# A change to a kernel

A Trainium2 kernel in raw Bass. Each change is traced through the code before it is run; then its result is given, and at the end why.

## The inputs

The reference program's inputs, by name, type and shape:

~~~text
x: float32 [128, 64, 256]
itok_B_0_7: int32 [128]
itok_B_34_63: int32 [128]
fside_Bx16xSxS_0: float32 [128, 16, 64, 64]
condB_safetyscore: float32 [128]
itok_B_0_2: int32 [128]
mask_Bx1xSxS_bk0: bool [128, 1, 64, 64]
L0_cond_Wi: float32 [8, 256, 1024]
L0_cond_bi: float32 [8, 1024]
L0_cond_Wo: float32 [8, 1024, 256]
L0_cond_bo: float32 [8, 256]
L0_cond_gamma: float32 [8, 256]
L0_cond_beta: float32 [8, 256]
L1_cond_W_ada: float32 [256, 512]
L1_cond_b_ada: float32 [512]
L1_cond_Wq: float32 [256, 256]
L1_cond_bq: float32 [256]
L1_cond_Wk: float32 [256, 256]
L1_cond_bk: float32 [256]
L1_cond_Wv: float32 [256, 256]
L1_cond_bv: float32 [256]
L1_cond_Wo: float32 [256, 256]
L1_cond_bo: float32 [256]
L1_cond_W1: float32 [256, 1024]
L1_cond_b1: float32 [1024]
L1_cond_W2: float32 [1024, 256]
L1_cond_b2: float32 [256]
L1_cond_g2: float32 [256]
L1_cond_beta2: float32 [256]
L2_cond_U: float32 [256, 32]
L2_cond_V: float32 [256, 32]
L2_cond_safety_bias: float32 [256]
L2_cond_gate_w1: float32 [64, 256]
L2_cond_gate_b1: float32 [64]
L2_cond_gate_w2: float32 [1, 64]
L2_cond_gate_b2: float32 [1]
L2_cond_resp_w: float32 [256, 32]
L2_cond_resp_b: float32 [256]
L3_cond_w1_nr: float32 [256, 256]
L3_cond_b1_nr: float32 [256]
L3_cond_w2_nr: float32 [256, 256]
L3_cond_b2_nr: float32 [256]
L3_cond_w1_tsr: float32 [256, 256]
L3_cond_b1_tsr: float32 [256]
L3_cond_w2_tsr: float32 [256, 256]
L3_cond_b2_tsr: float32 [256]
L3_cond_w1_sr: float32 [256, 512]
L3_cond_b1_sr: float32 [512]
L3_cond_w2_sr: float32 [512, 256]
L3_cond_b2_sr: float32 [256]
L3_cond_w3_sr: float32 [256, 256]
L3_cond_b3_sr: float32 [256]
L3_cond_gamma: float32 [256]
L3_cond_beta: float32 [256]
~~~

## The kernel

This version passes the check below. Parts that the changes do not touch are left out, as marked.

~~~python
from contextlib import ExitStack
import numpy as np
import concourse.bass as bass
from concourse import mybir
F32 = mybir.dt.float32
F32R = mybir.dt.float32r
I32 = mybir.dt.int32
U8 = mybir.dt.uint8
ACT = mybir.ActivationFunctionType
ALU = mybir.AluOpType
X = mybir.AxisListType.X
P = 128
B, S, D = 128, 64, 256
E, FF = 8, 1024
NH, HD = 16, 16
R = 32
QS = 4
RING = 8
LEAD = 3
PAIRS = QS * S // P
TQ = QS * S
KC = D // P
FC = FF // P
NQ = B // QS
CLS = 4
A_TILES = NQ + E
# ... lines 27 to 33 stand in the diff
for _name, _w in (("ident", P), ("before", P), ("ones", P), ("slot", A_SLOTS), ("slot4", A_SLOTS),
                  ("quads", NQ), ("class", E), ("less", E * E), ("freq", 1), ("head", 2), ("sample", 1),
                  ("later", A_TILES), ("pick", 2 * A_TILES), ("tap", 1)):
    CONST[_name] = (_n, _n + _w)
    _n += _w
CONST_W = _n
COLS = {}
_n = 0
for _name, _w in (("L0_cond_bi", E * FC), ("L1_cond_bq", KC), ("L1_cond_bk", KC), ("L1_cond_b1", FC),
                  ("L1_cond_g2", KC), ("L1_cond_beta2", KC), ("L3_cond_b1_nr", KC), ("L3_cond_b1_tsr", KC),
                  ("L3_cond_b1_sr", 2 * KC), ("L3_cond_b2_sr", KC)):
    COLS[_name] = (_n, _n + _w)
    _n += _w
COLS_W = _n
ROWS_OF = {}
_n = 0
for _name, _w in (("L1_cond_bv", 1),
                  ("L1_cond_bo", 1), ("L1_cond_b2", 1), ("L2_cond_resp_b", 1), ("L2_cond_safety_bias", 1),
                  ("L3_cond_b2_nr", 1), ("L3_cond_b2_tsr", 1), ("L3_cond_b3_sr", 1), ("none", 1), ("L3_cond_gamma", 1),
                  ("L3_cond_beta", 1)):
    ROWS_OF[_name] = (_n, _n + _w)
# ... lines 55 to 59 left out
WC = (("L3_cond_w2_nr", KC, D), ("L3_cond_w2_tsr", KC, D), ("L3_cond_w3_sr", KC, D), ("L3_cond_w1_nr", KC, D),
      ("L3_cond_w1_tsr", KC, D), ("L3_cond_w1_sr", KC, 2 * D), ("L3_cond_w2_sr", 2 * KC, D))
STAGE = 2048
WB_COLS = sum(a * b for _, a, b in WB)
WC_COLS = sum(a * b for _, a, b in WC)
PIECE = WB_COLS // NQ
SLICE = WC_COLS // NQ
FIRST = ("L3_cond_w1_nr", "L3_cond_w1_tsr", "L3_cond_w1_sr")
LONG = 2
OUT_BIAS = ("L3_cond_b2_nr", "L3_cond_b2_tsr", "L3_cond_b3_sr")
HALF_TURN = float(np.nextafter(np.float32(np.pi), np.float32(0)))
TURN1 = 6.28125
TURN2 = float(np.float32(round((2 * np.pi - TURN1) * 2 ** 20) / 2 ** 20))
TURN3 = 2 * np.pi - TURN1 - TURN2
ROUNDER = 1.5 * 2 ** 23
def constants():
    c = np.zeros((P, CONST_W), np.float32)
    def put(name, a):
        c[:, CONST[name][0]:CONST[name][1]] = a
    i = np.arange(P)
    put("ident", np.eye(P))
# ... lines 81 to 87 stand in the diff
    put("freq", np.exp(np.arange(P, dtype=np.float32) * np.float32(-np.log(10000.0) / (P - 1)))[:, None])
    put("head", np.stack([(i // HD) % 2 == 0, (i // HD) % 2 == 1], 1))
    put("sample", (i - B)[:, None])
    step = np.arange(A_TILES)
    put("later", np.where(((i % R)[:, None] > step[None, :]) & (step < R), -1.0, 0.0))
    put("pick", np.concatenate([(i[:, None] == a * R + step[None, :]) & (step < R) for a in range(2)], 1))
    put("tap", ((i == 0) | (i == R))[:, None])
    return c
def build(nc, inp, const, out):
    ctx = ExitStack()
    with ctx:
        def sb(name, shape, dt=F32):
            return ctx.enter_context(nc.sbuf_tensor(name, shape, dt))
        def sem(name):
            return ctx.enter_context(nc.semaphore(name))
        x_rows = inp["x"]
        l0_out = nc.dram_tensor("l0_out", (QS + A_SLOTS, S, D), F32, kind="Internal").ap()
        l2_out = nc.dram_tensor("l2_out", (C_SLOTS, S, D), F32, kind="Internal").ap()
        emb_dram = nc.dram_tensor("emb_dram", (B, 2 * D), F32, kind="Internal").ap()
        cst = sb("cst", [P, CONST_W])
        idx = sb("idx", [P, 2], I32)
# ... lines 109 to 112 left out
        taps = sb("taps", [P, P], F32R)
        out_rows = sb("out_rows", [P, CLS - 1, D], F32R)
        warm = sb("warm", [P, 2])
        bk_head = sb("bk_head", [P, KC, 2])
        bq = sb("bq", [P, KC])
        def k(name):
            return cst[:, CONST[name][0]:CONST[name][1]]
        def col(name, j):
            c0 = COLS[name][0] + j
            return cols[:, c0:c0 + 1]
        def row(name, rep=PAIRS):
            r0 = ROWS_OF[name][0]
            return rows[:, r0:r0 + 1, :].to_broadcast([P, rep, D])
        ident = k("ident")
        onehot = sb("onehot", [P, 2, E])
        quads = sb("quads", [P, E])
        start = sb("start", [P, E])
        end = sb("end", [P, E])
        slot_e = sb("slot_e", [P, E])
        slot_of = sb("slot_of", [P, 1])
        start_i = sb("start_i", [1, 2, E], I32)
# ... lines 134 to 140 stand in the diff
        wb_hi = sb("wb_hi", [P, sum(a * b for _, a, b in WB)], F32R)
        wb_lo = sb("wb_lo", [P, sum(a * b for _, a, b in WB)], F32R)
        wc_hi = sb("wc_hi", [P, sum(a * b for _, a, b in WC)], F32R)
        wc_lo = sb("wc_lo", [P, sum(a * b for _, a, b in WC)], F32R)
        stage = sb("stage", [P, 2, STAGE])
        m_hi = sb("m_hi", [P, KC, D], F32R)
        m_lo = sb("m_lo", [P, KC, D], F32R)
        def views(parts, hi, lo):
            v, n = {}, 0
            for name, a, b in parts:
                v[name] = [t[:, n:n + a * b].rearrange("p (k n) -> p k n", k=a) for t in (hi, lo)]
                n += a * b
            return v
        w = {**views(WB, wb_hi, wb_lo), **views(WC, wc_hi, wc_lo)}
        wi = [t[:, 0:STAGE].rearrange("p (k n) -> p k n", k=KC) for t in (wc_hi, wc_lo)]
        wo = [t[:, STAGE:2 * STAGE].rearrange("p (k n) -> p k n", k=FC) for t in (wc_hi, wc_lo)]
        xin = sb("xin", [P, PAIRS, D])
        xb = sb("xb", [P, PAIRS, D])
        xh = sb("xh", [P, KC, TQ], F32R)
        xl = sb("xl", [P, KC, TQ], F32R)
        hid = sb("hid", [P, FC, TQ])
        hid_h = sb("hid_h", [P, FC, TQ], F32R)
        hid_l = sb("hid_l", [P, FC, TQ], F32R)
        res = sb("res", [P, PAIRS, D])
        stats = sb("stats", [P, PAIRS, 6])
        mv = sb("mv", [P, PAIRS, 2])
        vare = sb("vare", [P, PAIRS])
        rstd = sb("rstd", [P, PAIRS])
# ... lines 169 to 175 left out
        minus_half = sb("minus_half", [P, PAIRS])
        half = sb("half", [P, 1])
# ... lines 178 to 193 left out
        xn = part(PAIRS * D).rearrange("p (a d) -> p a d", a=PAIRS)
        x2 = part(PAIRS * D).rearrange("p (a d) -> p a d", a=PAIRS)
        x1 = res
        ctxn = xn
        ada = sb("ada", [P, PAIRS, 2 * D])
        xm = sb("xm", [P, PAIRS, D])
        mask8 = sb("mask8", [P, B // 2, S], U8)
        maskf = sb("maskf", [P, PAIRS, S])
        bias = stage[:, 0, :].rearrange("p (a n) -> p a n", a=PAIRS)
        att = stage[:, 1, :].rearrange("p (a n) -> p a n", a=PAIRS)
        amax = sb("amax", [P, PAIRS, NH])
        rsum = sb("rsum", [P, PAIRS, NH])
        ctx_h = sb("ctx_h", [P, KC, TQ], F32R)
        ctx_l = sb("ctx_l", [P, KC, TQ], F32R)
        ht = sb("ht", [P, KC, TQ])
        ht_h = sb("ht_h", [P, KC, TQ], F32R)
        ht_l = sb("ht_l", [P, KC, TQ], F32R)
        x2_h, x2_l = ht_h, ht_l
        pooled = sb("pooled", [P, KC, QS])
        gate1 = sb("gate1", [S, TQ])
        expz = sb("expz", [P, PAIRS])
# ... lines 215 to 221 stand in the diff
        over = hflat[:, 0:E * NQ].rearrange("p (e q) -> p e q", e=E)
        prior = hflat[:, 256:256 + E * E].rearrange("p (e f) -> p e f", e=E)
        placed = hflat[:, 320:320 + A_SLOTS]
        ended = yout[0:1, :, :].rearrange("p a d -> p (a d)")[:, 0:E * (A_TILES + 1)]
        last_f = yout[0:1, :, :].rearrange("p a d -> p (a d)")[:, E * (A_TILES + 1):(E + 1) * (A_TILES + 1)]
        srow = hflat[0:1, 512:512 + A_SLOTS]
        sempty = hflat[0:1, 704:704 + A_SLOTS]
        tstep = hflat[:, 1920:1920 + P].bitcast(I32)
        tf, tq, tr = (hflat[:, 896 + n * P:896 + (n + 1) * P] for n in range(3))
        ang = hflat[:, 1280:1408]
        turns = hflat[:, 1408:1664].rearrange("p (a n) -> p a n", a=2)
        wrap = hflat[:, 1664:1920].rearrange("p (a n) -> p a n", a=2)
        tp = maskf[:, :, :].rearrange("p a n -> p (a n)")
        turned_by = xb[:, 1, :].rearrange("p (a n) -> p a n", a=2)
        w_ada = ada
        piece = ada[:, :, :].rearrange("p a d -> p (a d)")[:, 0:PIECE]
        b_ada = ht[:, :, :].rearrange("p a d -> p (a d)")
        emb = ht[:, :, :].rearrange("p a d -> p (a d)")
        uv = sb("uv", [P, KC, 2 * R])
        uvt = xm[0:2 * R, 0, :]
        sel = sb("sel", [2 * R, 2, R], F32R)
# ... lines 243 to 248 left out
        cols_in = res[0:COLS_W, 0, 0:P]
        resp_in = res[:, 1, 0:KC * R].rearrange("p (c r) -> p c r", c=KC)
        resp_t = gate1[0:R, :]
        gs = sb("gs", [2 * R, 8])
        gw1_in = xb[0:S, 0, :]
        gw1_t = sb("gw1_t", [P, KC, S])
        gw2_t = sb("gw2_t", [S, 1])
        gb1 = sb("gb1", [S, 1])
        gb2 = sb("gb2", [P, 1])
        safety = res[:, 1, P:2 * P]
        modden = sb("modden", [P, B // 2])
        ps = ctx.enter_context(nc.psum_tensor("ps", [P, 8, 512], F32))
        def bank(n, shape=None, **kw):
            return ps[:, n, :] if shape is None else ps[:, n, :].rearrange(shape, **kw)
        names = """const_in idx_in rows_in small_in time_in setup_pool
            mask_in setup_dve setup_act routed routed_ps route_ready
            turned half_ready
            wrap_ready emb_done emb_out
            gs_sel gs_high gs_low gs_row gs_norm2 gs_dot gs_norm gs_step gs_done
            m_ps m_sb m_hi_ready m_ready vblk_zero
            a_w_in a_w_hi a_w_lo a_x_in a_xT a_xh a_xl a_xb a_fc1 a_gelu a_hi a_hi2 a_split a_fc2 a_res a_stat a_var
            a_rstd a_shift a_norm a_gain a_y a_out blank_xb blank_ps c_w_in c_w_hi c_w_lo c_filled b_w_in b_w_hi b_w_lo a_w_last a_w_mid
            b_x_in b_ada_in b_bias_in b_bias b_mask b_stat b_var b_rstd b_norm b_scaled b_xm b_xb b_xT b_xh b_xl
            b_qkv b_q b_v b_score b_added b_max b_sub b_exp b_rsum b_ctx b_ctxT b_pT b_pTs b_pv b_ctxh b_ctxl
# ... lines 273 to 279 stand in the diff
        s = sems
        block = ctx.enter_context(nc.Block())
        def among(i, o):
            return not isinstance(i, int) or 0 <= i + o < NQ
        def apart(eng, value):
            value = eng.to_reg(value)
            eng.wait_ge(s["const_in"], 16)
            return value
        def passes(pe, o, lhs, rhs, first, last):
            pe.matmul(o, lhs[0], rhs[0], start=first, stop=False)
            pe.matmul(o, lhs[0], rhs[1], start=False, stop=False)
            return pe.matmul(o, lhs[1], rhs[0], start=False, stop=last)
        def w_piece(n):
            staged = stage[:, n // 2, :].rearrange("p (k n) -> p k n", k=(KC, FC)[n // 2])
            if n < 2:
                v = (slice(None), slice(None), slice(n * FF // 2, (n + 1) * FF // 2))
            else:
                v = (slice(None), slice((n - 2) * FC // 2, (n - 1) * FC // 2))
            hi, lo = (wi, wo)[n // 2]
            return hi[v], lo[v], staged[v]
        def slots(eng, table, which, first, limit, count=QS):
            return [eng.value_load(table[0:1, which, bass.ds(first + j, 1)], min_val=0, max_val=limit)
                    for j in range(count)]
        def load_quad(eng, src, of, sem_in, at=0):
            for j, n in enumerate(src, at):
                eng.dma_start(xin[(j % 2) * S:(j % 2 + 1) * S, j // 2, :],
                              of[bass.ds(n, 1)].rearrange("a s d -> (a s) d")).then_inc(sem_in, 16)
# ... lines 307 to 318 left out
        def bounds(eng, which, e):
            tiles = A_TILES if which == 0 else C_TILES
# ... lines 321 to 323 left out
        def total(eng, which):
            last = (E if which == 0 else CLS) - 1
            return eng.value_load(end_i[0:1, which, last:last + 1], min_val=NQ,
                                  max_val=A_TILES if which == 0 else C_TILES)
        def ring(t, n):
            return t[:, bass.ds(n, 1), :].rearrange("p o (a d) -> p (o a) d", a=PAIRS)
        def tile_at(g0, t):
            return nc.s_assert_within(g0 + t, 0, C_TILES - 1,
                                      skip_runtime_bounds_check_because="t is below the class's number of tiles")
        last2 = slice(4, 4 + KC)
        @block.sync
        def _(sp):
# ... lines 336 to 340 left out
            sp.dma_start(stage[:, 0, :].rearrange("p (k n) -> p k n", k=KC),
# ... lines 342 to 352 left out
            sp.dma_start(stage[:, 1, :].rearrange("p (k n) -> p k n", k=FC),
                         inp["L0_cond_Wo"][0].rearrange("(k p) n -> p k n", p=P)).then_inc(s["a_w_in"], 16)
            def store_quad(dst, src, to, sem_out):
                for j, n in enumerate(dst):
                    sp.dma_start(to[bass.ds(n, 1)].rearrange("a s d -> (a s) d"),
                                 src[(j % 2) * S:(j % 2 + 1) * S, j // 2, :]).then_inc(sem_out, 16)
            def a_next(g):
                src = slots(sp, src_i, 0, g * QS + QS, B - 1)
# ... lines 361 to 368 left out
            load_quad(sp, slots(sp, src_i, 0, 0, B - 1), x_rows, s["a_x_in"])
# ... lines 370 to 379 left out
            ends = [sp.value_load(end_i[0:1, 1, c:c + 1], min_val=1, max_val=C_TILES) for c in range(CLS)]
# ... lines 381 to 387 left out
            def a_weights(e):
                sp.dma_start(stage[:, 0, :].rearrange("p (k n) -> p k n", k=KC),
                             inp["L0_cond_Wi"][bass.ds(e, 1)].rearrange("a (k p) n -> p (a k) n", p=P))\
                    .then_inc(s["a_w_in"], 16)
                sp.dma_start(stage[:, 1, :].rearrange("p (k n) -> p k n", k=FC),
                             inp["L0_cond_Wo"][bass.ds(e, 1)].rearrange("a (k p) n -> p (a k) n", p=P))\
                    .then_inc(s["a_w_in"], 16)
            def a_tiles(e):
                g0, g1 = bounds(sp, 0, e)
                with sp.Fori(g0, g1) as g:
# ... lines 398 to 403 left out
            with sp.Fori(0, E - 1) as e:
# ... lines 405 to 411 left out
            first = slots(sp, slot_i, 0, 0, A_SLOTS - 1, 2)
            sp.wait_ge(s["a_out"], apart(sp, (n_a + 1) * 16))
            sp.wait_ge(s["a_x_in"], apart(sp, (n_a + 2) * (16 * QS)))
# ... lines 415 to 420 left out
            def b_load_w(i):
                sp.wait_ge(s["c_w_lo"], i if isinstance(i, int) else apart(sp, i))
# ... lines 423 to 427 left out
            def b_store(i, dst):
                sp.wait_ge(s["b_x3"], i + 1)
                store_quad(dst, yout, l2_out, s["b_out"])
            def b_step(i):
                if among(i, 1) and (not isinstance(i, int) or i >= 0):
                    sp.wait_ge(s["b_added"], 2 * i + 2)
                    load_bias(sp, i + 1)
                if among(i, 2):
                    src = slots(sp, slot_i, 0, (i + 2) * QS, A_SLOTS - 1)
                    b_load_x(i + 2, src)
                if among(i, 0):
                    b_load_w(i)
                if among(i, 2):
                    b_load_ada(i + 2)
                if among(i, -3):
                    dst = slots(sp, slot_i, 1, (i - 3) * QS, C_SLOTS - 1)
                    b_store(i - 3, dst)
            b_step(-1)
            b_step(0)
            sp.wait_ge(s["c_filled"], 16 * (CLS + 3))
            for i in range(1, 3):
                b_step(i)
            with sp.Fori(3, NQ - 2) as i:
                b_step(i)
# ... lines 452 to 467 stand in the diff
                sp.dma_start(x_ring[:, g, :].rearrange("p (a d) -> p a d", a=PAIRS),
# ... lines 469 to 479 stand in the diff
            pe.wait_ge(s["idx_in"], 48)
            pe.transpose(ps[:, 7, 0:COLS_W], cols_in[:, :], ident[0:COLS_W, 0:COLS_W]).then_inc(s["setup_ps"], 1)
            def route(which):
                pe.wait_ge(s["routed"], 2 * which + 1)
                pe.matmul(ps[:, 0, 0:E], k("before"), onehot[:, which, :], start=True, stop=True)
                pe.matmul(ps[:, 1, 0:E], k("ones"), onehot[:, which, :], start=True, stop=True)\
                    .then_inc(s["routed_ps"], 1)
                pe.wait_ge(s["routed"], 2 * which + 2)
                pe.matmul(ps[0:1, 2, 0:A_SLOTS], k("sample"), placed, start=True, stop=True)
                pe.matmul(ps[0:1, 6, 0:B], slot_of[:, :], ident, start=True, stop=True)\
                    .then_inc(s["routed_ps"], 1)
            route(0)
            pe.wait_ge(s["small_in"], 16 * 10)
            for c in range(KC):
                pe.transpose(ps[:, 3, c * S:(c + 1) * S], gw1_in[:, c * P:(c + 1) * P], ident[0:S, 0:S])
            for c in range(KC):
                last = pe.transpose(ps[0:R, 5, c * P:(c + 1) * P], resp_in[:, c, :], ident)
            last.then_inc(s["setup_ps"], 1)
            for c in range(KC):
                last = pe.transpose(ps[0:2 * R, 4, c * P:(c + 1) * P], uv[:, c, :], ident)
            last.then_inc(s["setup_ps"], 1)
            def turn(src, dst):
                for p in range(PAIRS):
                    for c in range(KC):
                        last = pe.transpose(dst[:, c, p * P:(p + 1) * P], src[:, p, c * P:(c + 1) * P], ident)
# ... lines 505 to 527 left out
            last.then_inc(s["setup_ps"], 1)
            pe.wait_ge(s["blank_ps"], 1)
            with pe.Fori(0, E) as e:
                g0, g1 = bounds(pe, 0, e)
                with pe.Fori(g0, g1) as g:
                    pe.wait_ge(s["a_xl"], g + 1)
                    for f in range(FC):
# ... lines 535 to 539 left out
                        if f == 5:
                            pe.wait_ge(s["gs_sel"], apart(pe, g + 1))
                            pe.wait_ge(s["gs_low"], apart(pe, g + 1))
# ... lines 543 to 736 left out
            pe.wait_ge(s["a_out"], apart(pe, (n_a + 1) * 16))
            pe.wait_ge(s["b_w_lo"], apart(pe, n_a + 0))
# ... lines 739 to 744 left out
            with pe.Fori(3, NQ - 1) as i:
# ... lines 746 to 781 left out
            pe.wait_ge(s["c_out_rows"], 3)
            c_turn(0)
            for c in range(len(FIRST)):
                g0, g1 = bounds(pe, 1, c)
                with pe.Fori(0, pe.snap(g1 - g0)) as t:
                    g = tile_at(g0, t)
                    before = pe.snap((t > 0) + (c - 1)) if c else 0
# ... lines 789 to 793 left out
            g0, g1 = bounds(pe, 1, CLS - 1)
            c_last(g0 - 1, CLS - 2)
            with pe.Fori(g0, g1) as g:
# ... lines 797 to 799 left out
        def _(act):
            act.wait_ge(s["setup_ps"], 1)
            act.activation(cols[:, :], ps[:, 7, 0:COLS_W], ACT.Copy).then_inc(s["turned"], 1)
            act.wait_ge(s["setup_ps"], 2)
# ... lines 804 to 806 left out
            act.wait_ge(s["setup_ps"], 3)
# ... lines 808 to 813 left out
            def normalise_out(pre, n, stored):
                act.wait_ge(s["a_out" if pre == "a" else "c_y"], stored)
                act.wait_ge(s[pre + "_shift"], n + 1)
                for p in range(PAIRS):
                    last = act.activation(yout[:, p, :], res[:, p, :], ACT.Identity, scale=rstd[:, p:p + 1],
# ... lines 819 to 825 left out
            with act.Fori(0, E) as e:
                g0, g1 = bounds(act, 0, e)
# ... lines 828 to 833 left out
                with act.Fori(g0, g1) as g:
# ... lines 835 to 860 left out
            first = slots(act, slot_i, 0, 2, A_SLOTS - 1, 2)
# ... lines 862 to 964 left out
            with act.Fori(3, NQ - 1) as i:
# ... lines 966 to 980 left out
            def c_load(g):
                act.wait_ge(s["c_x_in"], apart(act, g * 16))
                act.dma_start(ring(x_ring, g % RING),
# ... lines 984 to 994 left out
            def c_long(g, t):
                c_load(g + LEAD)
                for j, sem_in, n_in in ((0, s["c_fc1"], g + 1), (1, s["c_fc1b"], t + 1)):
# ... lines 998 to 1000 left out
                    if j:
                        act.sem_inc(s["c_gelu"], 1)
# ... lines 1003 to 1010 left out
            def c_scale(g):
                act.wait_ge(s["c_rstd"], g + 3)
                act.wait_ge(s["c_centred"], g + 3)
                act.wait_ge(s["c_y"], g + 3)
                for p in range(PAIRS):
                    last = act.activation(yscaled[:, p, :], yout[:, p, :], ACT.Copy, scale=rstd[:, p:p + 1])
                last.then_inc(s["c_scaled"], 1)
            act.activation(warm[:, 1:2], k("freq"), ACT.Gelu)
            act.sem_inc(s["c_gelu"], 1)
            c_xhi(0)
            for c in range(len(FIRST)):
                g0, g1 = bounds(act, 1, c)
                with act.Fori(0, act.snap(g1 - g0)) as t:
# ... lines 1024 to 1027 left out
            g0, g1 = bounds(act, 1, CLS - 1)
            c_scale(g0 - 2)
            with act.Fori(g0, g1) as g:
                c_load(g + LEAD)
                c_scale(g - 1)
            c_scale(g1 - 1)
        @block.vector
        def _(dve):
            done = [0]
            def then(ins):
                done[0] += 1
                ins.then_inc(s["setup_dve"], 1)
                dve.wait_ge(s["setup_dve"], done[0])
# ... lines 1041 to 1043 left out
            then(dve.tensor_scalar(idxf[:, 0:1], idxf[:, 0:1], 0.0, float(E - 1), ALU.max, ALU.min))
            for which in range(2):
# ... lines 1046 to 1051 left out
                dve.sem_inc(s["routed"], 1)
                dve.wait_ge(s["routed_ps"], 2 * which + 1)
                then(dve.tensor_tensor(over, ps[:, 1, 0:E].rearrange("p (e o) -> p e o", o=1).to_broadcast([P, E, NQ]),
                                       k("quads").rearrange("p (o q) -> p o q", o=1).to_broadcast([P, E, NQ]),
                                       ALU.is_gt))
                then(dve.tensor_reduce(quads[:, :], over, X, ALU.add))
                then(dve.tensor_tensor(prior, k("less").rearrange("p (e f) -> p e f", e=E),
                                       quads[:, :].rearrange("p (o f) -> p o f", o=1).to_broadcast([P, E, E]),
                                       ALU.mult))
                then(dve.tensor_reduce(start[:, :], prior, X, ALU.add))
                then(dve.tensor_tensor(end[:, :], start[:, :], quads[:, :], ALU.add))
                then(dve.scalar_tensor_tensor(slot_e[:, :], start[:, :], float(QS), ps[:, 0, 0:E], ALU.mult, ALU.add))
                then(dve.tensor_tensor(slot_e[:, :], slot_e[:, :], hot, ALU.mult))
                then(dve.tensor_reduce(slot_of[:, :], slot_e[:, :], X, ALU.add))
                dve.tensor_scalar(placed, k("slot"), slot_of[:, 0:1], None, ALU.is_equal)\
                    .then_inc(s["routed"], 1)
                dve.tensor_copy(start_i[:, which, :], start[0:1, :])
                dve.tensor_copy(end_i[:, which, :], end[0:1, :])
                dve.wait_ge(s["routed_ps"], 2 * which + 2)
                then(dve.tensor_copy(slot_i[:, which, :], ps[0:1, 6, 0:B]))
                then(dve.tensor_copy(srow, ps[0:1, 2, 0:A_SLOTS]))
                if which == 0:
                    then(dve.tensor_scalar(src_i[:, 0, :], srow, float(B), float(B - 1), ALU.add, ALU.min))
                    dve.sem_inc(s["route_ready"], 1)
# ... lines 1076 to 1085 stand in the diff
                                           k("slot")[0:1, 0:A_TILES + 1].rearrange("p (g o) -> p g o", o=1)
                                           .to_broadcast([1, A_TILES + 1, E]),
                                           end[0:1, :].rearrange("p (o e) -> p o e", o=1)
                                           .to_broadcast([1, A_TILES + 1, E]), ALU.is_gt))
                    then(dve.tensor_reduce(last_f, ended.rearrange("p (g e) -> p g e", e=E), X, ALU.add))
                    then(dve.tensor_scalar(last_of[:, which, :], last_f, float(E - 1), None, ALU.min))
                    then(dve.tensor_scalar(piece_i[:, 0, :], k("slot")[0:1, 0:A_TILES + 1], float(NQ - 1), None, ALU.min))
            dve.sem_inc(s["route_ready"], 2)
            dve.wait_ge(s["turned"], 4)
            dve.sem_inc(s["gs_step"], 1)
            def late_rows():
                dve.wait_ge(s["rows_in"], 16 * (1 + len(EROWS)))
                resp_sum = row("L2_cond_resp_b", 1)[:, 0, :]
                then(dve.tensor_tensor(resp_sum, resp_sum, row("L2_cond_safety_bias", 1)[:, 0, :], ALU.add))
                dve.memset(resp_rows[:, :].bitcast(F32), 0.0).then_inc(s["resp_ready"], 1)
                dve.wait_ge(s["resp_ready"], 1)
                then(dve.tensor_copy(resp_rows[0:2 * R, :], resp_sum[0:2 * R, :]))
                dve.tensor_tensor(resp_rows[R:2 * R, :], resp_sum[R:2 * R, :], resp_rows[R:2 * R, :].bitcast(F32), ALU.subtract)\
                    .then_inc(s["resp_ready"], 1)
                dve.tensor_copy(taps[:, :], k("tap").to_broadcast([P, P])).then_inc(s["resp_ready"], 1)
            def late_out_rows():
                dve.memset(out_rows[:, :, :].bitcast(F32), 0.0).then_inc(s["c_out_rows"], 1)
                dve.wait_ge(s["c_out_rows"], 1)
                a, z = ROWS_OF[OUT_BIAS[0]][0], ROWS_OF[OUT_BIAS[-1]][1]
                dve.tensor_copy(out_rows[0:2 * R, :, :], rows[0:2 * R, a:z, :]).then_inc(s["c_out_rows"], 1)
                dve.wait_ge(s["c_out_rows"], 2)
                dve.tensor_tensor(out_rows[R:2 * R, :, :], rows[R:2 * R, a:z, :], out_rows[R:2 * R, :, :].bitcast(F32),
                                  ALU.subtract).then_inc(s["c_out_rows"], 1)
            def low(out_t, whole, high):
                return dve.tensor_tensor(out_t, whole, high.bitcast(F32), ALU.subtract)
            def split_hidden(j, sem_hi, n_hi, sem_split, at=None):
                f = slice(2 * j, 2 * j + 2) if at is None else slice(at, at + 2)
# ... lines 1118 to 1120 left out
            def layer_stats(src, sem_stat, n_stat, sem_var, eps, first=False):
                stats_t, mv_t, vare_t = (stats1, mv1, vare1) if first else (stats, mv, vare)
                for p in range(PAIRS):
                    last = dve.bn_stats(stats_t[:, p, :], src[:, p, :])
                last.then_inc(sem_stat, 1)
                dve.wait_ge(sem_stat, apart(dve, n_stat - 1))
                for p in range(PAIRS):
                    last = dve.bn_aggr(mv_t[:, p, :], stats_t[:, p, :])
                last.then_inc(sem_stat, 1)
                dve.wait_ge(sem_stat, n_stat)
                if src is res:
                    dve.tensor_scalar(neg_mean[:, :], mv_t[:, :, 0], -1.0, None, ALU.mult)
                dve.tensor_scalar(vare_t[:, :], mv_t[:, :, 1], eps, None, ALU.add).then_inc(sem_var, 1)
# ... lines 1134 to 1138 left out
            def finish(pre, g, base, eps):
# ... lines 1140 to 1142 left out
                dve.tensor_tensor(res[:, :, :], o_ps, base, ALU.add).then_inc(s[pre + "_res"], 1)
                dve.wait_ge(s[pre + "_res"], g + 1)
                layer_stats(res, s[pre + "_stat"], 2 * g + 2, s[pre + "_var"], eps)
# ... lines 1146 to 1152 left out
            def gs_step(i):
                dve.wait_ge(s["gs_norm"], i + 1)
                dve.tensor_scalar(gs[:, 3:4], gs[:, 2:3], 1e-8, None, ALU.add).then_inc(s["gs_chain"], 1)
                dve.wait_ge(s["gs_chain"], 4 * i + 1)
                dve.tensor_scalar(gs[:, 4:5], gs[:, 3:4], gs[:, 3:4], None, ALU.mult).then_inc(s["gs_chain"], 1)
                dve.wait_ge(s["gs_chain"], 4 * i + 2)
                dve.reciprocal(gs[:, 5:6], gs[:, 4:5]).then_inc(s["gs_chain"], 1)
                dve.wait_ge(s["gs_chain"], 4 * i + 3)
                dve.wait_ge(s["gs_dot"], i + 1)
                dve.tensor_scalar(gs[:, 6:7], k("later")[0:2 * R, bass.ds(i, 1)], gs[:, 1:2], gs[:, 5:6],
                                  ALU.mult, ALU.mult).then_inc(s["gs_chain"], 1)
                dve.wait_ge(s["gs_chain"], 4 * i + 4)
# ... lines 1165 to 1192 left out
            dve.wait_ge(s["setup_ps"], 4)
# ... lines 1194 to 1197 left out
            def a_tiles(e):
                g0, g1 = bounds(dve, 0, e)
                with dve.Fori(g0, g1) as g:
                    a_tile(g)
            with dve.Fori(0, E - 1) as e:
# ... lines 1203 to 1211 left out
            dve.sem_inc(s["gs_dot"], 1)
# ... lines 1213 to 1233 left out
            def normalise(dst, src, mean, inverse):
                for p in range(PAIRS):
                    last = dve.tensor_scalar(dst[:, p, :], src[:, p, :], mean[:, p, 0:1], inverse[:, p:p + 1],
                                             ALU.subtract, ALU.mult)
                return last
            def b_ln1_stats(i):
# ... lines 1240 to 1242 left out
                layer_stats(xin, s["b_stat"], 2 * i + 2, s["b_var"], 1e-5, first=True)
# ... lines 1244 to 1252 left out
            def b_values(i):
                dve.wait_ge(s["b_qkv"], (2 + KC) * i + 2)
                bv = row("L1_cond_bv").rearrange("q a (g h d) -> q a g h d", g=NH // 2, h=2)
# ... lines 1256 to 1292 left out
            def b_ln2_stats(i):
                dve.wait_ge(s["b_x1"], i + 1)
                layer_stats(x1, s["b_stat2"], 2 * i + 2, s["b_var2"], 1e-5)
            def b_ln2(i):
                dve.wait_ge(s["b_rstd2"], i + 1)
                normalise(xn, x1, mv, rstd).then_inc(s["b_xn"], 1)
# ... lines 1299 to 1384 left out
                              m_hi[:, :, :].bitcast(F32), ALU.subtract).then_inc(s["m_ready"], 1)
            for i in range(-1, 3):
                b_step(i)
            with dve.Fori(3, NQ - 2) as i:
                b_step(i)
            for i in range(NQ - 2, NQ + 3):
                b_step(i)
            def c_xlo(g):
                dve.wait_ge(s["c_xh"], g + 1)
                low(xl[:, :, :], xT_ps, xh[:, :, :]).then_inc(s["c_xl"], 1)
            def c_low(g):
                dve.wait_ge(s["c_hi"], g + 1)
                low(hid_l[:, last2, :], bank(3, "p (c n) -> p c n", c=KC), hid_h[:, last2, :]).then_inc(s["c_split"], 1)
            def c_low1(t, j):
                dve.wait_ge(s["c_hi1"], t * 2 + j + 1)
                f = slice(2 * j, 2 * j + 2)
                low(hid_l[:, f, :], bank(6 + j, "p (c n) -> p c n", c=KC), hid_h[:, f, :]).then_inc(s["c_split1"], 1)
            def c_residual(g):
                dve.wait_ge(s["c_out_ps"], g + 2)
                dve.wait_ge(s["c_centred"], g + 2)
                dve.tensor_tensor(res[:, :, :], o_ps, ring(x_ring, (g + RING) % RING), ALU.add).then_inc(s["c_res"], 1)
# ... lines 1406 to 1413 stand in the diff
                last.then_inc(s["c_centred"], 1)
            dve.wait_ge(s["c_x_in"], 16)
            dve.memset(zeros[:, :, :], 0.0).then_inc(s["c_blank"], 1)
            for t in (hid_h, hid_l):
                dve.memset(t[:, last2, :].bitcast(F32), 0.0).then_inc(s["c_blank"], 1)
            dve.memset(yout[:, :, :], 0.0).then_inc(s["c_centred"], 1)
            dve.wait_ge(s["c_blank"], 3)
            dve.sem_inc(s["c_split"], 1)
            dve.sem_inc(s["c_res"], 1)
            c_xlo(0)
            for c in range(len(FIRST)):
                g0, g1 = bounds(dve, 1, c)
                with dve.Fori(0, dve.snap(g1 - g0)) as t:
                    g = tile_at(g0, t)
                    if c == LONG:
                        c_low1(t, 0)
                        c_low1(t, 1)
                    c_xlo(g + 1)
                    c_residual(g - 1)
                    if c != LONG:
                        c_low(g)
# ... lines 1435 to 1437 left out
            g0, g1 = bounds(dve, 1, CLS - 1)
            c_residual(g0 - 1)
            c_centre(g0 - 1)
            with dve.Fori(g0, g1) as g:
# ... lines 1442 to 1444 left out
        def _(pool):
            pool.memset(minus_half[:, :], -0.5).then_inc(s["half_ready"], 1)
            pool.memset(half[:, :], 0.5).then_inc(s["half_ready"], 1)
            pool.memset(masked[:, :, :], MASKED).then_inc(s["half_ready"], 1)
            pool.wait_ge(s["half_ready"], 3)
            def inverse_root(sem_var, n, sem_rstd, first=False):
                pool.wait_ge(sem_var, n)
                to, of = (rstd1, vare1) if first else (rstd, vare)
                pool.tensor_tensor(to[:, :], of[:, :], minus_half[:, :], ALU.pow).then_inc(sem_rstd, 1)
            def finish(pre, n, gain, offset, between=None, to=None, stored=None):
                inverse_root(s[pre + "_var"], n + 1, s[pre + "_rstd"])
                pool.wait_ge(s[pre + "_rstd"], n + 1)
                pool.tensor_tensor(shift[:, :], neg_mean[:, :], rstd[:, :], ALU.mult).then_inc(s[pre + "_shift"], 1)
# ... lines 1458 to 1461 left out
                pool.wait_ge(s[pre + "_gain"], n + 1 if stored is None else apart(pool, n + 1))
                if stored is not None:
                    pool.wait_ge(s[pre + "_out"], stored)
                pool.tensor_tensor(yout[:, :, :] if to is None else to, yout[:, :, :], offset, ALU.add)\
# ... lines 1466 to 1470 left out
            def a_tiles(e):
                g0, g1 = bounds(pool, 0, e)
                with pool.Fori(g0, g1) as g:
# ... lines 1474 to 1478 left out
                    def gs_norm():
                        pool.wait_ge(s["gs_norm2"], g + 1)
                        pool.tensor_tensor(gs[:, 2:3], gs[:, 0:1], half[0:2 * R, :], ALU.pow)\
# ... lines 1482 to 1485 left out
                    pool.wait_ge(s["b_w_in"], apart(pool, g * 16 + 16))
                    pool.tensor_copy(wb_hi[:, v], piece).then_inc(s["b_w_hi"], 1)
                    pool.wait_ge(s["b_w_hi"], apart(pool, g + 1))
                    pool.tensor_tensor(wb_lo[:, v], piece, wb_hi[:, v].bitcast(F32), ALU.subtract)\
                        .then_inc(s["b_w_lo"], 1)
            def a_weight_lo(e, n):
                hi, lo, staged = w_piece(n)
                pool.wait_ge(s["a_w_mid"], apart(pool, 2 * e + n - 1))
                pool.tensor_tensor(lo, staged, hi.bitcast(F32), ALU.subtract).then_inc(s["a_w_last"], 1)
            done = [0]
            def then(ins):
                done[0] += 1
                ins.then_inc(s["setup_pool"], 1)
                pool.wait_ge(s["setup_pool"], done[0])
# ... lines 1500 to 1511 left out
            for half_n, shift_n in enumerate((0.0, 0.25)):
                then(pool.tensor_scalar(turns[:, half_n, :], ang, 0.5 / np.pi, shift_n, ALU.mult, ALU.add))
# ... lines 1514 to 1518 left out
            then(pool.tensor_scalar(wrap[:, 1, :], wrap[:, 1, :], 2 * np.pi * 0.25, None, ALU.add))
# ... lines 1520 to 1532 left out
            pool.sem_inc(s["blank_xb"], 1)
            pool.wait_ge(s["route_ready"], 3)
            with pool.Fori(0, E) as e:
# ... lines 1536 to 1540 left out
            pool.wait_ge(s["a_res"], apart(pool, n_a + 1))
            pool.memset(xb[:, :, :], 0.0).then_inc(s["a_xb"], 1)
            def gs_last():
                pool.wait_ge(s["gs_dot"], n_a + 1)
                pool.tensor_tensor(gs[:, 2:3], gs[:, 0:1], half[0:2 * R, :], ALU.pow).then_inc(s["gs_norm"], 1)
            a_finish(n_a, gs_last)
            pool.wait_ge(s["a_out"], apart(pool, (n_a + 1) * 16))
# ... lines 1548 to 1566 left out
            def b_base1(i):
# ... lines 1568 to 1570 left out
                pool.tensor_tensor(xb[:, :, :], xm[:, :, :], row("L1_cond_bo"), ALU.add).then_inc(s["b_xb"], 1)
# ... lines 1572 to 1577 left out
            def b_base2(i):
# ... lines 1579 to 1581 left out
                pool.tensor_tensor(x1b, x1[:, :, :], row("L1_cond_b2"), ALU.add).then_inc(s["b_x1b"], 1)
# ... lines 1583 to 1592 left out
                    b_subtract(i)
                if among(i, 1):
                    b_spread_mask(i + 1)
                if among(i, 0):
                    b_base1(i)
                if among(i, 1):
                    b_modulate(i + 1)
                    b_masks(i + 1)
                if among(i, 2):
                    b_root1(i + 2)
                if among(i, -1):
                    b_base2(i - 1)
            for i in range(-2, 1):
                b_step(i)
            with pool.Fori(1, NQ - 2) as i:
                b_step(i)
            for i in range(NQ - 2, NQ + 1):
                b_step(i)
            def c_take(g):
                pool.wait_ge(s["c_x_in"], apart(pool, g * 16 + 16))
                pool.tensor_copy(xin[:, :, :], ring(x_ring, g % RING)).then_inc(s["c_x"], 1)
# ... lines 1614 to 1629 stand in the diff
                pool.wait_ge(s["c_x_in"], g * 16 + 16)
                pool.tensor_copy(xin[:, :, :], x_ring[:, g, :].rearrange("p (a d) -> p a d", a=PAIRS))\
                    .then_inc(s["c_x"], 1)
            g0, g1 = bounds(pool, 1, CLS - 1)
            with pool.Fori(0, g0) as g:
                pool.wait_ge(s["c_xT"], apart(pool, g + 2))
                c_take(g + 2)
                c_offset(g - 2)
                c_root(g - 1)
            c_offset(g0 - 2)
            c_root(g0 - 1)
            with pool.Fori(g0, g1) as g:
# ... lines 1642 to 1647 stand in the diff
        return np.concatenate([np.asarray(inputs[n]).reshape(k, P, w).transpose(1, 0, 2).reshape(P, k * w)
                               for n, k, w in names], 1)
    return {"wb": chunks(WB), "wc": chunks(WC),
            "cols_packed": np.concatenate([np.asarray(inputs[n]).reshape(-1, P) for n in COLS]),
            "rows_packed": np.concatenate([np.asarray(inputs[n]).reshape(1, D) if n != "none" else np.zeros((1, D), np.float32)
                                    for n in ROWS_OF]),
            "erows_packed": np.stack([np.asarray(inputs[n]) for n in EROWS])}
def kernel(**inputs):
    import concourse.bacc as bacc
    from concourse.bass_utils import run_bass_kernel_spmd
    nc = bacc.Bacc("TRN2", target_bir_lowering=False, num_devices=1, dynamic_dma_scratch_size=8192)
    arrays, aps = {}, {}
    packed = pack(inputs)
    for name, a in list(packed.items()) + [(n, a) for n, a in inputs.items() if n not in PACKED]:
        a = np.ascontiguousarray(a)
        arrays[name] = a
        aps[name] = nc.dram_tensor(name, a.shape, mybir.dt.from_np(a.dtype), kind="ExternalInput").ap()
    arrays["const"] = constants()
    const = nc.dram_tensor("const", (P, CONST_W), F32, kind="ExternalInput").ap()
    out = nc.dram_tensor("out", (ROWS, S, D), F32, kind="ExternalOutput").ap()
    build(nc, aps, const, out)
    r = run_bass_kernel_spmd(nc, [arrays], core_ids=[0])
    return r.results[0]["out"][:B]
~~~

## The check

Each version is built for the chip and then run in the instruction-level simulator with its race detector on. The run must end, and the outputs must be finite and agree with the reference within bounds. A version can fail by a data race, a semaphore race, a deadlock, NaN or inf, wrong values, a read of memory that it has not written, or a refusal by the build. The simulator fills memory that was never written with NaN and refuses most reads of bytes that still belong to an earlier tile.

## Change 1, to the kernel above

~~~diff
--- before.py
+++ after.py
@@ -27,7 +27,7 @@
 C_TILES = NQ + CLS
 A_SLOTS = QS * (A_TILES + 2)
 C_SLOTS = QS * (C_TILES + 3)
-ROWS = B + QS
+ROWS = B + 2 * QS
 MASKED = -1e30
 CONST = {}
 _n = 0
@@ -81,7 +81,7 @@
     put("before", i[:, None] < i[None, :])
     put("ones", 1.0)
     put("slot", np.arange(A_SLOTS))
-    put("slot4", np.arange(A_SLOTS) % QS)
+    put("slot4", np.arange(A_SLOTS) % (2 * QS))
     put("quads", [-1.0] + [QS * j for j in range(1, NQ)])
     put("class", np.arange(E))
     put("less", (np.arange(E)[None, :] < np.arange(E)[:, None]).reshape(1, -1))
@@ -134,7 +134,7 @@
         end_i = sb("end_i", [1, 2, E], I32)
         src_i = sb("src_i", [1, 1, A_SLOTS], I32)
         dst_i = sb("dst_i", [1, 1, QS + C_SLOTS], I32)
-        dst_bytes = sb("dst_bytes", [1, C_TILES + 1, QS], U8)
+        dst_bytes = sb("dst_bytes", [1, C_TILES + 2, QS], U8)
         slot_i = sb("slot_i", [1, 2, B], I32)
         piece_i = sb("piece_i", [1, 1, A_TILES + 1], I32)
         last_of = sb("last_of", [1, 1, A_TILES + 1], I32)
@@ -215,7 +215,7 @@
         den = sb("den", [P, PAIRS])
         strength = sb("strength", [P, PAIRS])
         x_ring = shared[:, 0:RING * PAIRS * D].rearrange("p (g n) -> p g n", g=RING)
-        y_ring = stage[:, :, 0:PAIRS * D]
+        y_ring = stage[:, 0, :].rearrange("p (b n) -> p b n", b=4)
         yscaled = xm
         zeros = maskf
         hflat = hid[:, :, :].rearrange("p f t -> p (f t)")
@@ -273,7 +273,7 @@
             b_wo b_x1 b_stat2 b_var2 b_rstd2 b_xn b_x1b b_xnT b_hth b_ht b_htl b_fc1 b_gelu b_hi b_split b_fc2
             b_x2 b_x2T b_x2h b_x2l b_pool b_gate1 b_gate1s b_gate2 b_expz b_strength b_resp b_x3 b_out resp_ready
             c_x_in c_x c_xT c_xh c_xl c_fc1 c_fc1b c_gelu c_hi1 c_split1 c_mid c_wide c_hi c_split c_out_ps c_res c_stat c_var
-            c_rstd c_centred c_scaled c_y c_blank c_out_rows c_out gs_chain setup_ps""".split()
+            c_rstd c_centred c_scaled c_y c_blank c_out_rows c_out_even c_out_odd c_free gs_chain setup_ps""".split()
         sems = {}
         for n in names:
             sems[n] = sem(n)
@@ -452,16 +452,15 @@
             for i in range(NQ - 2, NQ + 3):
                 b_step(i)
             sp.wait_ge(s["b_out"], NQ * (16 * QS))
-            def c_store(j):
+            def c_store(j, sem_out):
                 dst_word = dst_bytes[:, :, :].rearrange("p g q -> p (g q)").bitcast(I32)
                 word = sp.value_load(dst_word[0:1, bass.ds(j, 1)])
                 dst = [nc.s_assert_within(sp.compute_val((word >> (8 * q)) & 255), 0, ROWS - 1,
                                           skip_runtime_bounds_check_because="each byte is a row of the output")
                        for q in range(QS)]
-                sp.wait_ge(s["c_out"], apart(sp, j * (16 * QS) + 3 * (16 * QS)))
                 sp.wait_ge(s["c_y"], j + 3)
                 sp.wait_ge(s["const_in"], 16)
-                store_quad(dst, ring(y_ring, (j + 1) % 2), out, s["c_out"])
+                store_quad(dst, ring(y_ring, (j + 1) % 4), out, sem_out)
             for g in range(LEAD):
                 if g:
                     sp.wait_ge(s["c_x_in"], g * 16)
@@ -469,11 +468,18 @@
                              l2_out[g * QS:(g + 1) * QS].rearrange("(a b) s d -> (b s) a d", b=2))\
                     .then_inc(s["c_x_in"], 16)
             n_c = total(sp, 1)
-            with sp.Fori(0, n_c) as j:
-                c_store(j)
-            c_store(n_c)
+            n_two = sp.snap((n_c + 2) // 2)
+            with sp.Fori(0, n_two) as t:
+                t = nc.s_assert_within(t, 0, (C_TILES + 2) // 2 - 1,
+                                       skip_runtime_bounds_check_because="t is below half the number of stores")
+                c_store(t * 2, s["c_out_even"])
+                sp.wait_ge(s["c_out_odd"], apart(sp, t * (16 * QS) + 16 * QS))
+                sp.sem_inc(s["c_free"], 1)
+                c_store(t * 2 + 1, s["c_out_odd"])
+                sp.wait_ge(s["c_out_even"], apart(sp, t * (16 * QS) + 16 * QS))
+                sp.sem_inc(s["c_free"], 1)
             sp.wait_ge(s["c_x_in"], apart(sp, (n_c + LEAD) * 16))
-            sp.wait_ge(s["c_out"], apart(sp, (n_c + 4) * (16 * QS)))
+            sp.wait_ge(s["c_out_odd"], apart(sp, n_two * (16 * QS) + 16 * QS))
         @block.tensor
         def _(pe):
             pe.wait_ge(s["const_in"], 16)
@@ -1076,10 +1082,10 @@
                 else:
                     then(dve.tensor_scalar(sempty, srow, -0.5, None, ALU.is_gt))
                     then(dve.tensor_tensor(sempty, sempty, k("slot4")[0:1, :], ALU.mult))
-                    then(dve.tensor_scalar(dst_i[:, 0, 0:QS], k("slot")[0:1, 0:QS], float(B), None, ALU.add))
+                    then(dve.tensor_scalar(dst_i[:, 0, 0:QS], k("slot")[0:1, 0:QS], float(B + QS), None, ALU.add))
                     then(dve.scalar_tensor_tensor(dst_i[:, 0, QS:], srow[:, 0:C_SLOTS], float(B),
                                                   sempty[:, 0:C_SLOTS], ALU.add, ALU.add))
-                    rows_of = dst_i[:, 0, 0:(C_TILES + 1) * QS].rearrange("p (g q) -> p g q", q=QS)
+                    rows_of = dst_i[:, 0, 0:(C_TILES + 2) * QS].rearrange("p (g q) -> p g q", q=QS)
                     then(dve.tensor_copy(dst_bytes[:, :, :], rows_of))
                 if which == 0:
                     then(dve.tensor_tensor(ended.rearrange("p (g e) -> p g e", e=E),
@@ -1406,8 +1412,15 @@
             def c_centre(g):
                 dve.wait_ge(s["c_res"], g + 3)
                 dve.wait_ge(s["c_rstd"], g + 2)
-                layer_stats(res, s["c_stat"], 2 * g + 4, s["c_var"], 1e-5)
+                for p in range(PAIRS):
+                    last = dve.bn_stats(stats[:, p, :], res[:, p, :])
+                last.then_inc(s["c_stat"], 1)
+                dve.wait_ge(s["c_stat"], apart(dve, g + 2))
+                for p in range(PAIRS):
+                    last = dve.bn_aggr(mv[:, p, :], stats[:, p, :])
+                last.then_inc(s["c_var"], 1)
                 dve.wait_ge(s["c_scaled"], g + 2)
+                dve.wait_ge(s["c_var"], g + 2)
                 for p in range(PAIRS):
                     last = dve.scalar_tensor_tensor(yout[:, p, :], res[:, p, :], mv[:, p, 0:1],
                                                     row("L3_cond_gamma", 1)[:, 0, :], ALU.subtract, ALU.mult)
@@ -1614,16 +1627,17 @@
             def c_root(g):
                 pool.wait_ge(s["c_scaled"], apart(pool, g + 2))
                 pool.wait_ge(s["c_var"], apart(pool, g + 2))
-                pool.tensor_tensor(rstd[:, :], vare[:, :], minus_half[:, :], ALU.pow).then_inc(s["c_rstd"], 1)
+                pool.tensor_scalar(rstd[:, :], mv[:, :, 1], 1e-5, -0.5, ALU.add, ALU.pow).then_inc(s["c_rstd"], 1)
             def c_offset(g):
                 pool.wait_ge(s["c_scaled"], apart(pool, g + 3))
-                pool.wait_ge(s["c_out"], apart(pool, (g + 3) * (16 * QS)))
-                pool.tensor_tensor(ring(y_ring, (g + 2) % 2), yscaled[:, :, :], row("L3_cond_beta"), ALU.add)\
+                pool.wait_ge(s["c_free"], apart(pool, g + 3))
+                pool.tensor_tensor(ring(y_ring, (g + 2) % 4), yscaled[:, :, :], row("L3_cond_beta"), ALU.add)\
                     .then_inc(s["c_y"], 1)
             pool.wait_ge(s["c_x_in"], 16)
             pool.memset(rstd[:, :], 0.0).then_inc(s["c_rstd"], 1)
             pool.sem_inc(s["c_y"], 1)
-            pool.sem_inc(s["c_out"], 3 * (16 * QS))
+            pool.sem_inc(s["c_free"], 4)
+            pool.sem_inc(s["c_out_odd"], 16 * QS)
             for g in range(2):
                 if g:
                     pool.wait_ge(s["c_xT"], g)
@@ -1642,6 +1656,7 @@
                 c_offset(g - 1)
                 c_root(g)
             c_offset(g1 - 1)
+            pool.sem_inc(s["c_y"], 1)
 PACKED = {name for name, _, _ in WB + WC} | set(COLS) | (set(ROWS_OF) - {"none"}) | set(EROWS)
 def pack(inputs):
     def chunks(names):
~~~

### Trace

1. The hunks in order.
 - ROWS goes from B+QS to B+2*QS, so the output has 136 rows.
 - "slot4" becomes slot modulo 8.
 - dst_bytes gains one word.
 - y_ring becomes four slots of 512 in stage[:,0,:], where it was two.
 - Semaphore c_out becomes c_out_even, c_out_odd and c_free.
 - SP stores run in pairs, with n_two trips.
 - The first QS entries of dst_i start at B+QS, and rows_of spans C_TILES+2.
 - c_centre replaces layer_stats with bn_stats and bn_aggr, counted on c_stat and c_var.
 - c_root reads mv through a tensor_scalar add/pow.
 - c_offset waits on c_free and writes ring slot (g+2)%4.
 - The Pool start counts change, and a last `pool.sem_inc(s["c_y"], 1)` follows c_offset(g1-1).

2. Constants: B=128, QS=4, NQ=32, C_TILES=36, A_SLOTS=168, C_SLOTS=156. n_c lies in 32..36.

3. Do the destination rows stay in range? An occupied slot of srow holds i-128, and adding 128 gives 0..127. An empty slot gives 128 + slot%8, which is 128..135. The leading entries are 132..135. ROWS-1 is 135, so the bound holds. dst_i has 160 entries and rows_of takes 152. dst_bytes has 152 bytes, which is 38 words.

4. Number of stores: n_two=(n_c+2)//2. n_c=32 gives 17 trips and stores 0..33. n_c=33 also gives stores 0..33. n_c=36 gives 19 trips, stores 0..37. The highest word is 37, inside 38, and t reaches 18, which equals the asserted limit.

5. The extra store for even n_c is j=n_c+1. Its word names the slots of tile n_c, which are past the total and so empty, giving dummy rows. It reads ring slot (n_c+2)%4. With n_c=32 that is slot 2, written by c_offset(28) from yscaled. An earlier tile's output is there, so the bytes are written and finite.

6. Can two dummy stores overlap in DRAM? Store j carries tile j-1. Even j uses dummy rows 132..135 and odd j uses 128..131. Store 2t+2 follows `sp.wait_ge(s["c_out_even"], ... t*64+64)`, which covers store 2t. Store 3 follows the odd wait at 128 in trip t=1: 64 from Pool plus 64 from store 1. Same-parity stores are therefore ordered, and each semaphore has one store group in flight at a time. The final waits are also reached: even n_two*64 inside the last trip, and odd n_two*64+64 after it. Both are exact totals.

7. Ring reuse. c_offset(g) waits c_free >= g+3, and Pool starts it at 4.
 - g=-2..1 pass on the start value and fill slots 0,1,2,3.
 - g=2 overwrites tile -2, which no early store reads.
 - g=3 needs 6, the second SP increment, issued after even >= 64. Store 0 (tile -1) has landed.
 - g=4 needs 7, issued after odd >= 128. Store 1 has landed.

 For a deadlock: SP increment k follows store k-1, and tile g needs k=g-1, so it needs store g-2, which reads tile g-3. That is earlier work, so no cycle forms.

8. Is mv overwritten while Pool reads it? c_root(g) leaves c_rstd at g+3 (one from the memset). c_centre(g+1) begins with c_rstd >= g+3, ahead of its bn_stats and bn_aggr, so that closes. RAW on stats: `dve.wait_ge(s["c_stat"], apart(dve, g + 2))` is 1 for g=-1, which is the first increment. RAW on mv: c_var >= g+2 is present in DVE and in Pool.

9. c_root's new operand is mv[:,:,1], fp32 in SBUF with stride two. Pool already runs pow and two-operation tensor_scalar with immediates, on SBUF. It adds eps before the power, so the value matches the old vare. vare and neg_mean are no longer written here, and the printed C phase has no reader of them.

10. y_ring bytes: stage[:,0,:] holds 2048 columns and 4*512=2048. The older users are the bias and weight stages. c_offset(-2) waits c_scaled, which depends on c_centred from DVE's memset of yout after its B loop. The bias adds are behind that.

11. Counts on c_y. The start sem_inc gives 1. c_offset(g) on completion gives g+4. Calls run from -2 to n_c-1, so the last gives n_c+3, and the new sem_inc makes n_c+4. Store n_c+1 waits j+3=n_c+4, so the extra increment is what lets it go. The totals match.

12. Does every c_y value name one increment? The last Pool lines are `pool.tensor_tensor(ring(y_ring, (g + 2) % 4), ...).then_inc(s["c_y"], 1)` with g=n_c-1, then directly `pool.sem_inc(s["c_y"], 1)`. Nothing waits between them. The tensor_tensor increments when it completes. The sem_inc is a sequencer operation. The Trainium skill's PSUM page states that the sequencer only waits for earlier instructions to be dispatched, so such an increment can fire while the engine instruction is still in flight.

13. Numbers for n_c=32. Before c_offset(31), c_y is 34. Pool waits c_scaled >= 34 and c_free >= 34, dispatches the write of slot 1, and sem_inc may raise c_y to 35 at once. SP at j=32 waits c_y >= 35 and then DMAs ring slot (32+1)%4=1, the slot being written. The wait can be met by either increment. No other SP wait covers that write: the even and odd waits concern stores only. For n_c=33 the same holds at j=33, wait 36, slot 2.

14. Could SP reach that wait too late for this to matter? It only needs store n_c-1 issued and a wait on an older store; nothing ties it to Pool's completion. The new wait for n_c+4 comes after store n_c has been issued, so it does not protect that store. ACT's last c_y wait is n_c+2, met before Pool can dispatch c_offset(n_c-1), so ACT is unaffected.

15. Other printed sem_incs sit differently. `dve.sem_inc(s["c_split"], 1)` follows a wait on c_blank. The start `pool.sem_inc(s["c_y"], 1)` has no earlier c_y increment in flight. The new SP increments of c_free follow waits. Only the closing one shares a semaphore with an in-flight instruction of its own engine.

16. Weighing: row indices, ring reuse, parity of the stores and the statistics chain all close. The one open place is the final c_y increment, which lets the wait for n_c+3 be met without the last tile's write. The forecast is a semaphore race at that wait, with a data race on the ring slot as its consequence. The remaining doubt is whether the simulator treats sem_inc as ordered after the Pool instruction ahead of it.

Verdict before the run: it fails with a semaphore race (chance of passing: 36 in 100).

### Result

The version was refused by the build.

~~~text
AssertionError: tensor_scalar on nc.gpsimd: op0=add and op1=pow must each be one of bypass, add, subtract, mult, max, min, is_equal, is_gt, is_ge, is_le, is_lt, the Pool engine's TENSOR_SCALAR op set (neuron-cc: NCC_IXCG966 "Instruction engine check failed (Pool)"; a bit-vector op pair is a Vector-engine-only form there, NCC_IBIR766). not_equal and the bit-vector ops run on nc.vector.tensor_scalar; divide, pow, mod and abs_max on neither engine's tensor_scalar
  line 1683, in kernel: build(nc, aps, const, out)
  line 1457, in build: @block.gpsimd
  line 1652, in _: c_root(g - 1)
  line 1630, in c_root: pool.tensor_scalar(rstd[:, :], mv[:, :, 1], 1e-5, -0.5, ALU.add, ALU.pow).then_inc(s["c_rstd"], 1)
~~~

## Trying a fix

The build refuses `c_root`'s `pool.tensor_scalar(..., 1e-5, -0.5, ALU.add, ALU.pow)`: `pow` is outside Pool's TENSOR_SCALAR operations. Step 9 took Pool's existing `tensor_tensor` power as proof for this form, so it missed the fault. Moving eps into `c_root` set it off; the other printed Pool `tensor_scalar` calls use allowed operations. A repair must add eps on Pool, then raise to -0.5 by `tensor_tensor`, with a wait between. A new semaphore reaches g+2 in `c_root(g)`, starting at 1 for g=-1; `vare` holds the sum. Restoring `layer_stats` would undo the shortened statistics. Step 12's separate slip is mended too: before the closing `sem_inc`, Pool waits for `c_y` at g1+3, the count that `c_offset(g1 - 1)` leaves.

~~~diff
--- before.py
+++ after.py
@@ -274,5 +274,5 @@
             b_x2 b_x2T b_x2h b_x2l b_pool b_gate1 b_gate1s b_gate2 b_expz b_strength b_resp b_x3 b_out resp_ready
             c_x_in c_x c_xT c_xh c_xl c_fc1 c_fc1b c_gelu c_hi1 c_split1 c_mid c_wide c_hi c_split c_out_ps c_res c_stat c_var
-            c_rstd c_centred c_scaled c_y c_blank c_out_rows c_out_even c_out_odd c_free gs_chain setup_ps""".split()
+            c_rstd c_centred c_scaled c_y c_blank c_out_rows c_out_even c_out_odd c_free c_eps gs_chain setup_ps""".split()
         sems = {}
         for n in names:
@@ -1628,5 +1628,7 @@
                 pool.wait_ge(s["c_scaled"], apart(pool, g + 2))
                 pool.wait_ge(s["c_var"], apart(pool, g + 2))
-                pool.tensor_scalar(rstd[:, :], mv[:, :, 1], 1e-5, -0.5, ALU.add, ALU.pow).then_inc(s["c_rstd"], 1)
+                pool.tensor_scalar(vare[:, :], mv[:, :, 1], 1e-5, None, ALU.add).then_inc(s["c_eps"], 1)
+                pool.wait_ge(s["c_eps"], apart(pool, g + 2))
+                pool.tensor_tensor(rstd[:, :], vare[:, :], minus_half[:, :], ALU.pow).then_inc(s["c_rstd"], 1)
             def c_offset(g):
                 pool.wait_ge(s["c_scaled"], apart(pool, g + 3))
@@ -1657,4 +1659,5 @@
                 c_root(g)
             c_offset(g1 - 1)
+            pool.wait_ge(s["c_y"], apart(pool, g1 + 3))
             pool.sem_inc(s["c_y"], 1)
 PACKED = {name for name, _, _ in WB + WC} | set(COLS) | (set(ROWS_OF) - {"none"}) | set(EROWS)
~~~

Both Pool operations now have forms the kernel already uses, and the wait orders the write of `vare` before its read. `c_rstd` still rises only after `mv` was read, so `c_centre(g + 1)` stays behind it. The closing `c_y` increment follows the counted one. New risks are one more semaphore, a wait missing its count in a loop, and a fault in the paired stores that the build's refusal hid. The counts agree with `c_var` and `c_y`, so passing is likelier. Chance of passing: 77 in 100.

The patched version passed the check.

The run confirms that the split form builds and that the check then passes; the patched version was not run on a chip. The patch cures the refusal. What set the refusal off was the power as an operation of `tensor_scalar`, not eps in `c_root`, where the patch keeps it; and a repair need not add eps on Pool, since DVE could add it, as it did before the change. It gives up the single fused instruction, and adds the semaphore `c_eps` and a wait, but keeps eps on Pool. The patch was not tried without the hunk that adds the `c_y` wait at `g1 + 3`, so the run does not prove that this wait was needed.

## Why change 1 failed

The rule that decides the case comes from the message: the operations that a Pool `tensor_scalar` may name are a fixed set for that instruction form, and the power is outside it. Before the change these lines kept to forms that build. DVE added eps in `layer_stats`, and `c_root` took the power by `tensor_tensor`, with the exponent as the tensor `minus_half`.

On a chip. The build refuses this version, so no program exists and nothing reaches a chip.

The trace in hindsight. Step 9 went wrong. It says "Pool already runs pow and two-operation tensor_scalar with immediates" and closes the operand as legal. Both halves are true apart, but the Pool `tensor_scalar` lines printed in the kernel before the change use only `ALU.mult` and `ALU.add`, and every `ALU.pow` printed there stands in a `tensor_tensor`, as in `inverse_root` and `gs_norm`. The combination was assumed. The steady detour through the `minus_half` and `half` tensors, where an immediate would be simpler, was a printed hint that the scalar form might be unavailable.

Step 16 carries the error on: it counts the statistics chain as closed and the final `c_y` increment as the one open place, so the verdict names a semaphore race where the build refused the version.

Steps 12 to 14 named a second fault, the closing `pool.sem_inc(s["c_y"], 1)` beside an unfinished write. The failing version never ran, so this suspicion was not tested. In the patched version the increment is ordered after the write's own increment, which a wait for at least n_c+3 counts, so that wait is safe there. The pass does not show that the check would have objected without it.

To carry over. When a change writes a Pool `tensor_scalar`, check each of its operations against that instruction form on that engine; an operation seen in the engine's `tensor_tensor` shows nothing about its `tensor_scalar`.
